# A change to a kernel

A Trainium2 kernel in raw Bass. Each change is traced through the code before it is run; then its result is given, and at the end why.

## The inputs

The reference program's inputs, by name, type and shape:

~~~text
x: float32 [8, 256, 512]
ctx_2048: float32 [8, 256, 512]
L0_xattn_Wq: float32 [512, 512]
L0_xattn_bq: float32 [512]
L0_xattn_Wkv: float32 [512, 1024]
L0_xattn_bkv: float32 [1024]
L0_xattn_Wp: float32 [512, 512]
L0_xattn_bp: float32 [512]
L0_ffn_w_gating: float32 [2, 512, 2048]
L0_ffn_w_linear: float32 [2048, 512]
~~~

## The kernel

This version passes the check below. Parts that the changes do not touch are left out, as marked.

~~~python
import concourse.bass as bass
from concourse import mybir
from contextlib import ExitStack
import math
FP32 = mybir.dt.float32
BF16 = mybir.dt.bfloat16
FP16 = mybir.dt.float16
FP8 = mybir.dt.float8e4
U8 = mybir.dt.uint8
U16 = mybir.dt.uint16
ALU = mybir.AluOpType
ACT = mybir.ActivationFunctionType
AX_X = mybir.AxisListType.X
P = 128
T = 2048
D = 512
H = 16
HD = D // H
NT = T // P
DC = D // P
F = 2048
BANK = 512
PARTS = 3
GROUP = 4
NG = H // GROUP
RING = 6
UNITS = T // BANK
PBUF = 4
HB = H // 2
ROUND = 12582912.0
LN255 = math.log(255.0)
SCALE = float(1.0 / math.sqrt(HD))
EPS = 1e-5
E4M3_SHIFT = float(2 ** 20)
E4M3_LEAST = 24576.0
def wait(eng, sem, value):
    if isinstance(value, int) and value <= 0:
        return
    eng.wait_ge(sem, value)
def carry(eng, passed):
    eng.sem_inc(passed, 1)
def projections(nc, x2, c2, A_Wq, A_bq, A_Wkv, A_bkv, keep):
    k3T, vint, vsum, vscale, qint, stats, ident, identb = keep
    ctx = ExitStack()
    with ctx:
        sb = lambda name, shape, dt: ctx.enter_context(nc.sbuf_tensor(name, shape, dt))
        pb = lambda name: ctx.enter_context(nc.psum_tensor(name, [P, BANK], FP32))
        sem = lambda name: ctx.enter_context(nc.semaphore(name))
# ... lines 49 to 79 left out
        ps_kT = [ctx.enter_context(nc.psum_tensor(f"ps_kT{i}", [P, HB, P], BF16)) for i in range(2)]
        k_cols = k3T[:, :, :].rearrange("p h (c r e) -> p h c r e", r=P, e=2)
        s_wkv, s_wq, s_bias = sem("wkv_in"), sem("wq_in"), sem("biases_in")
        s_ctx = [sem(f"ctx_in{i}") for i in range(2)]
        s_x = [sem(f"x_in{i}") for i in range(2)]
# ... lines 85 to 101 left out
        s_stat, s_qkept, s_passed = sem("q_stats"), sem("q_scale_kept"), sem("passed")
        with nc.Block() as block:
# ... lines 104 to 123 left out
            def _(pool):
                nc.gpsimd.memset(ident[:, :], 0.0).then_inc(s_ident0, 1)
                pool.wait_ge(s_ident0, 1)
                nc.gpsimd.affine_select(out=ident[:, :], in_=ident[:, :], compare_op=ALU.not_equal, fill=1.0,
                                        base=0, pattern=[[-1, P]], channel_multiplier=1).then_inc(s_ident, 1)
                pool.wait_ge(s_ident, 1)
                nc.gpsimd.tensor_copy(identb[:, :], ident[:, :]).then_inc(s_identb, 1)
                nc.gpsimd.memset(ones[:, :], 1.0).then_inc(s_ones, 1)
            @block.scalar
            def _(act):
                act.dma_start(Wkv[:, :, :], A_Wkv.rearrange("(c p) n -> p c n", p=P)).then_inc(s_wkv, 16)
                act.dma_start(bk[:, :], A_bkv[0:D].partition_broadcast(P)).then_inc(s_bias, 16)
                act.dma_start(bv[:, :], A_bkv[D:2 * D].partition_broadcast(P)).then_inc(s_bias, 16)
                act.dma_start(bq[:, :], A_bq.partition_broadcast(P)).then_inc(s_bias, 16)
                def k_columns(i, n, p):
                    c = i if p == 0 else i - 1
                    for b in range(2):
                        act.wait_ge(s_kT_ps, n * 2 + b + 1)
                        out = k_cols[0:PARTS * HD, b * HB:(b + 1) * HB, bass.ds(c, 1), :, p]
                        nc.scalar.copy(out.rearrange("p h c r -> p h (c r)"), ps_kT[b][0:PARTS * HD, :, :]).then_inc(s_k3T, 1)
# ... lines 144 to 170 left out
                def k_transposes(n, p):
                    pe.wait_ge(s_klo, n + 1)
                    for b in range(2):
                        wait(pe, s_k3T, n * 2 - 1 + b)
                        for h in range(HB):
                            last = nc.tensor.transpose(ps_kT[b][0:PARTS * HD, h, :],
                                                       krep[:, p, b * HB + h, :, :].rearrange("t a d -> t (a d)"), identb[:, :])
                        last.then_inc(s_kT_ps, 1)
                def q_product(n, p):
                    pe.wait_ge(s_xT, n + 1)
                    wait(pe, s_qf, n)
                    for c in range(DC):
                        last = nc.tensor.matmul(ps_q[:, :], xT[:, p, c, :], Wq[:, c, :],
                                                start=(c == 0), stop=(c == DC - 1))
                    last.then_inc(s_q_ps, 1)
# ... lines 186 to 230 left out
            def _(dve):
                dve.wait_ge(s_bias, 48)
                nc.vector.tensor_scalar(bq[:, :], bq[:, :], SCALE, None, ALU.mult).then_inc(s_bq, 1)
                dve.wait_ge(s_bq, 1)
                def q_quantise(n, p):
                    qflat = qf[:, :, :].rearrange("p h d -> p (h d)")
                    dve.wait_ge(s_q_ps, n + 1)
                    nc.vector.scalar_tensor_tensor(out=qflat, in0=ps_q[:, :], scalar=SCALE, in1=bq[:, :],
                                                   op0=ALU.mult, op1=ALU.add).then_inc(s_qf, 1)
                    dve.wait_ge(s_qf, n + 1)
                    nc.vector.tensor_reduce(qmax[:, :], qf[:, :, :], axis=AX_X, op=ALU.max,
                                            apply_absolute_value=True).then_inc(s_qmax, 1)
                    dve.wait_ge(s_qmax, n + 1)
                    nc.vector.tensor_scalar(qscale[:, :], qmax[:, :], 1.0 / 127.0, 1e-8, ALU.mult, ALU.max).then_inc(s_qscale, 1)
                    dve.wait_ge(s_qscale, n + 1)
                    nc.vector.reciprocal(qrecip[:, :], qscale[:, :]).then_inc(s_qrecip, 1)
# ... lines 247 to 251 left out
                    nc.vector.tensor_scalar(qint[:, bass.ds(n * D, D)], qflat, ROUND, -ROUND,
                                            ALU.add, ALU.add).then_inc(s_qint, 1)
                    dve.wait_ge(s_qint, n + 1)
                    dve.wait_ge(s_qkept, n + 1)
                def body(i, n, p):
# ... lines 257 to 261 left out
                    dve.wait_ge(s_mv, n + 1)
                    nc.vector.tensor_scalar(mv[:, 1:2], mv[:, 1:2], EPS, None, ALU.add).then_inc(s_var, 1)
                    dve.wait_ge(s_std, n + 1)
                    nc.vector.reciprocal(rstd[:, :], std[:, :]).then_inc(s_rstd, 1)
# ... lines 266 to 273 left out
                    wait(dve, s_klo, n)
                    nc.vector.tensor_tensor(kflat, ps_k[:, :], bk[:, :], ALU.add).then_inc(s_kf, 1)
                    dve.wait_ge(s_kf, n + 1)
                    nc.vector.tensor_reduce(kmax[:, :], kf[:, :, :], axis=AX_X, op=ALU.max,
                                            apply_absolute_value=True).then_inc(s_kmax, 1)
                    dve.wait_ge(s_kmax, n + 1)
                    nc.vector.tensor_scalar(kscale[:, :], kmax[:, :], 1.0 / 127.0, 1e-8, ALU.mult, ALU.max).then_inc(s_kscale, 1)
                    dve.wait_ge(s_kscale, n + 1)
                    nc.vector.reciprocal(krecip[:, :], kscale[:, :]).then_inc(s_krecip, 1)
# ... lines 283 to 285 left out
                    dve.wait_ge(s_kdiv, n + 1)
                    nc.vector.tensor_scalar(kflat, kflat, ROUND, -ROUND, ALU.add, ALU.add).then_inc(s_kround, 1)
                    dve.wait_ge(s_kround, n + 1)
                    nc.vector.tensor_tensor(kf[:, :, :], kf[:, :, :], kscale[:, :].unsqueeze(2).broadcast_to([P, H, HD]),
                                            ALU.mult).then_inc(s_kval, 1)
                    dve.wait_ge(s_v_ps, n + 1)
                    nc.vector.tensor_tensor(Vf[:, bass.ds(n, 1), :].rearrange("p a d -> p (a d)"), ps_v[:, :],
                                            bv[:, :], ALU.add).then_inc(s_vf, 1)
                    dve.wait_ge(s_khi, n + 1)
                    nc.vector.tensor_tensor(kf[:, :, :], kf[:, :, :], krep[:, p, :, 0, :], ALU.subtract).then_inc(s_krest, 1)
# ... lines 296 to 312 left out
                nc.vector.tensor_reduce(vm4[:, :], ps_ctxT[:, :].rearrange("p (c t) -> p c t", c=DC),
                                        axis=AX_X, op=ALU.max).then_inc(s_vm4, 1)
                dve.wait_ge(s_vm4, 1)
                nc.vector.tensor_scalar(vscale[:, :], vm4[:, :], 1.0 / 127.0, 1e-8, ALU.mult, ALU.max).then_inc(s_vs, 1)
                dve.wait_ge(s_vs, 1)
                nc.vector.reciprocal(vr4[:, :], vscale[:, :]).then_inc(s_vr, 1)
# ... lines 319 to 321 left out
                dve.wait_ge(s_vrow, 1)
                nc.vector.tensor_tensor(Vf[:, :, :], Vf[:, :, :], ps_xT[:, :].unsqueeze(1).broadcast_to([P, NT, D]),
                                        ALU.mult).then_inc(s_vdiv, 1)
                dve.wait_ge(s_vdiv, 1)
                nc.vector.tensor_scalar(vint[:, :, :], Vf[:, :, :], ROUND, -ROUND, ALU.add, ALU.add).then_inc(s_vint, 1)
                dve.wait_ge(s_vint, 1)
                v4 = vint[:, :, :].rearrange("p (b a) d -> p b a d", a=4)
                nc.vector.tensor_tensor(vsum[:, :, :], v4[:, :, 0, :], v4[:, :, 1, :], ALU.add).then_inc(s_vpair, 1)
                dve.wait_ge(s_vpair, 1)
                nc.vector.tensor_tensor(vsum[:, :, :], vsum[:, :, :], v4[:, :, 2, :], ALU.add).then_inc(s_vpair, 1)
                dve.wait_ge(s_vpair, 2)
                nc.vector.tensor_tensor(vsum[:, :, :], vsum[:, :, :], v4[:, :, 3, :], ALU.add).then_inc(s_vsum, 1)
                dve.wait_ge(s_vsum, 1)
def attention(nc, x2, A_Wp, A_bp, A_wg, A_wl, x1_d, wg_d, wl_d, keep, x1_mv):
    k3T, vint, vsum, vscale, qint, stats, ident, identb = keep
    WG = 2 * D * F // P // NT
    WL = F * D // P // NT
    WC = WG + WL
# ... lines 340 to 344 left out
    with ctx:
        sb = lambda name, shape, dt: ctx.enter_context(nc.sbuf_tensor(name, shape, dt))
        sem = lambda name: ctx.enter_context(nc.semaphore(name))
        prob = sb("prob", [P, PBUF, T], U8)
        probT = sb("probT", [P, 2, NT, GROUP, P], FP16)
        qrep = sb("qrep", [P, H, PARTS, HD], BF16)
        q3T = sb("q3T", [P, H, P], BF16)
        Wp = sb("Wp", [P, DC, D], FP32)
        bp = sb("bp", [P, D], FP32)
        xres = sb("xres", [P, D], FP32)
        x1 = sb("x1", [P, D], FP32)
        attn = sb("attn", [P, DC, P], FP32)
        attnT = sb("attnT", [P, DC, P], FP32)
        rsum = sb("rsum", [P, H, HD], FP32)
        minus = sb("minus", [P, P], FP16)
        qs_act = sb("qs_act", [P, H], FP32)
        qs_dve = sb("qs_dve", [P, 2, H], FP32)
        max2 = sb("max2", [P, 2, 2], FP32)
        junk2 = sb("junk2", [P, 2, 2], FP32)
        bias = sb("bias", [P, 4], FP32)
        halves = sb("halves", [P, H, 2], FP32)
        total = sb("total", [P, H], FP32)
        rtotal = sb("rtotal", [P, H], FP32)
        bn = sb("bn2", [P, 6], FP32)
        mv = sb("mv2", [P, 2], FP32)
        w_neg = sb("w_neg", [P, WC], FP32)
        w_in = sb("w_in", [P, WC], FP32)
        w_sig = sb("w_sig", [P, WC], FP32)
        w_out = sb("w_out", [P, WC], BF16)
        ps = ctx.enter_context(nc.psum_tensor("scores", [P, RING * BANK], FP32))
        pm = ctx.enter_context(nc.psum_tensor("misc", [P, BANK], FP32))
        pt = ctx.enter_context(nc.psum_tensor("transposed", [P, NT // 2, P], BF16))
        pq = pm[:, :].bitcast(BF16).rearrange("p (h t) -> p h t", h=HB)
        pairs = prob[:, :, :].rearrange("p b k -> p (b k)").bitcast(BF16).rearrange("p (b c r) -> p b c r", b=PBUF, r=P)
        words = probT[:, :, :, :, :].rearrange("p g k j q -> p (g k j q)").bitcast(U16).rearrange(
            "p (g c e j q) -> p g c e j q", g=2, e=2, j=GROUP, q=P)
        s_scores = sem("scores_ready")
        s_max, s_bias = sem("half_max"), sem("bias_ready")
        s_exp = sem("exp_written")
        s_pT, s_probT = sem("prob_transposed_in_psum"), sem("prob_words_ready")
        s_qrep, s_qT, s_q3T = sem("q_repeated"), sem("q_transposed_in_psum"), sem("q_transposed")
        s_qsa, s_qsd = sem("q_scales_act"), sem("q_scales_dve")
        s_pv, s_attn = sem("pv_in_psum"), sem("attn_copied")
        s_total, s_rtotal, s_rsum = sem("softmax_sums"), sem("softmax_recips"), sem("recips_spread")
        s_R, s_attnT = sem("recip_rows_in_psum"), sem("attn_normalised")
        s_proj, s_x1 = sem("projection_in_psum"), sem("x1_ready")
        s_xres, s_xb, s_x1out = sem("x_in_again"), sem("x_biased"), sem("x1_stored")
        s_bn, s_mv, s_kept = sem("bn2_done"), sem("mean_var2"), sem("moments_kept")
        s_wabs = sem("w_abs")
        s_win, s_wsig, s_wsum, s_wr, s_wout = (sem("w_loaded"), sem("w_sigma"), sem("w_summed"),
                                               sem("w_rounded"), sem("w_stored"))
        s_Wp, s_bp, s_const, s_passed = sem("Wp_in"), sem("bp_in"), sem("constants"), sem("passed_b")
        def tile_loop(eng, body):
            body(0, True)
            with eng.Fori(1, NT) as t:
                body(t, False)
        def bank_free(unit):
            if unit >= RING:
                return 0, (unit - RING) // 2 + 1
            before = max(v for v in range(H * UNITS) if v % RING == unit % RING)
            return 1, before // 2 + 1
        with nc.Block() as block:
            @block.sync
            def _(sp):
                sp.dma_start(Wp[:, :, :], A_Wp.rearrange("(c p) n -> p c n", p=P)).then_inc(s_Wp, 16)
                sp.dma_start(bp[:, :], A_bp.partition_broadcast(P)).then_inc(s_bp, 16)
                def body(t, first):
                    if not first:
                        sp.wait_ge(s_x1, t)
                        carry(sp, s_passed)
                    sp.dma_start(xres[:, :], x2[bass.ds(t * P, P), :]).then_inc(s_xres, 16)
                tile_loop(sp, body)
            @block.gpsimd
            def _(pool):
                nc.gpsimd.memset(minus[:, :], -1024.0).then_inc(s_const, 1)
                def q_repeat(t):
                    src = qint[:, bass.ds(t * D, D)].rearrange("p (h d) -> p h d", h=H)
                    nc.gpsimd.tensor_copy(qrep[:, :, :, :], src.unsqueeze(2).broadcast_to([P, H, PARTS, HD])).then_inc(s_qrep, 1)
                q_repeat(0)
                pool.wait_ge(s_bp, 16)
                def spread(t):
                    pool.wait_ge(s_rtotal, t * NG + NG)
                    carry(pool, s_passed)
                    nc.gpsimd.tensor_copy(rsum[:, :, :], rtotal[:, :].unsqueeze(2).broadcast_to([P, H, HD])).then_inc(s_rsum, 1)
                    pool.wait_ge(s_xres, 16 * (t + 1))
                    nc.gpsimd.tensor_tensor(xres[:, :], xres[:, :], bp[:, :], ALU.add).then_inc(s_xb, 1)
                def store(t):
                    pool.wait_ge(s_x1, t + 1)
                    pool.dma_start(x1_d[bass.ds(t * P, P), :], x1[:, :]).then_inc(s_x1out, 16)
                    pool.wait_ge(s_x1out, (t + 1) * 16)
                def body(t, first):
                    wait(pool, s_wsum, t)
                    pool.dma_start(w_in[:, 0:WG], wg_flat[bass.ds(t, 1), :, :].rearrange("a p c -> p (a c)")).then_inc(s_win, 16)
                    pool.dma_start(w_in[:, WG:WC], wl_flat[bass.ds(t, 1), :, :].rearrange("a p c -> p (a c)")).then_inc(s_win, 16)
                    pool.wait_ge(s_qT, t * 2 + 2)
                    carry(pool, s_passed)
                    q_repeat(t + 1)
                    if not first:
                        spread(t - 1)
                    pool.wait_ge(s_win, t * 32 + 32)
                    carry(pool, s_passed)
                    nc.gpsimd.tensor_scalar(w_sig[:, :], w_in[:, :], E4M3_SHIFT, 0.0, ALU.mult, ALU.max).then_inc(s_wabs, 1)
                    nc.gpsimd.tensor_scalar(w_neg[:, :], w_in[:, :], -E4M3_SHIFT, 0.0, ALU.mult, ALU.max).then_inc(s_wabs, 1)
                    pool.wait_ge(s_wabs, t * 3 + 2)
                    nc.gpsimd.tensor_tensor(w_sig[:, :], w_sig[:, :], w_neg[:, :], ALU.add).then_inc(s_wabs, 1)
                    pool.wait_ge(s_wabs, t * 3 + 3)
                    carry(pool, s_passed)
                    nc.gpsimd.tensor_scalar(w_sig[:, :], w_sig[:, :], E4M3_LEAST, None, ALU.max).then_inc(s_wsig, 1)
                    pool.wait_ge(s_wsig, t + 1)
                    nc.gpsimd.tensor_tensor(w_in[:, :], w_in[:, :], w_sig[:, :], ALU.add).then_inc(s_wsum, 1)
                    pool.wait_ge(s_wsum, t + 1)
                    wait(pool, s_wout, t * 32)
# ... lines 457 to 459 left out
                    pool.dma_start(wld_flat[bass.ds(t, 1), :, :].rearrange("a p c -> p (a c)"), w_out[:, WG:WC]).then_inc(s_wout, 16)
                    if not first:
                        store(t - 1)
                tile_loop(pool, body)
                spread(NT - 1)
                store(NT - 1)
                pool.wait_ge(s_x1out, 16 * NT)
                pool.wait_ge(s_wout, 32 * NT)
            @block.tensor
            def _(pe):
                def pv_part(t, g, c):
                    if c == 0:
                        pe.wait_ge(s_probT, t * H + (g + 1) * GROUP)
                    nc.tensor.matmul(pm[:, 0:P], vsum[:, c, g * P:(g + 1) * P], minus[:, :], start=(c == 0), stop=False,
                                     skip_group_check=True)
                    for kb in range(4 * c, 4 * c + 4):
                        for j in range(GROUP):
                            last = nc.tensor.matmul(pm[j * HD:(j + 1) * HD, 0:P],
                                                    vint[:, kb, g * P + j * HD:g * P + (j + 1) * HD],
                                                    probT[:, g % 2, kb, j, :], start=False,
                                                    stop=(kb == NT - 1), skip_group_check=True)
                    if c == 3:
                        last.then_inc(s_pv, 1)
                def recip_rows(t):
                    pe.wait_ge(s_rsum, t + 1)
                    pe.wait_ge(s_attn, t * NG + NG)
                    for g in range(NG):
                        last = nc.tensor.matmul(pm[:, g * P:(g + 1) * P],
                                                rsum[:, g * GROUP:(g + 1) * GROUP, :].rearrange("p h d -> p (h d)"),
                                                ident[:, :], start=True, stop=True)
                    last.then_inc(s_R, 1)
                def project(t, c):
                    if c == 0:
                        pe.wait_ge(s_attnT, t + 1)
                    last = nc.tensor.matmul(pm[:, :], attnT[:, c, :], Wp[:, c, :], start=(c == 0), stop=(c == DC - 1),
                                            skip_group_check=True)
                    if c == DC - 1:
                        last.then_inc(s_proj, 1)
                def q_transposes(t, b):
                    pe.wait_ge(s_qrep, t + 1)
                    for h in range(HB):
                        last = nc.tensor.transpose(pq[0:PARTS * HD, h, :],
                                                   qrep[:, b * HB + h, :, :].rearrange("t a d -> t (a d)"), identb[:, :])
                    last.then_inc(s_qT, 1)
                def prob_transposes(t, h):
                    pe.wait_ge(s_exp, t * (2 * H) + 2 * (h + 1))
                    wait(pe, s_probT, t * H + h)
                    for c in range(NT // 2):
                        last = nc.tensor.transpose(pt[:, c, :], pairs[:, h % PBUF, c, :], identb[:, :])
                    last.then_inc(s_pT, 1)
                def jobs(h, t, first):
                    if h == 0:
                        if not first:
                            pe.wait_ge(s_attn, t * NG - 1)
                        q_transposes(t, 1)
                    if not first:
                        if h in (2, 3):
                            if h == 2:
                                pe.wait_ge(s_q3T, t * 2 + 2)
                            pv_part(t - 1, 3, 2 * h - 4)
                            pv_part(t - 1, 3, 2 * h - 3)
                        if h == 5:
                            recip_rows(t - 1)
                        if h in (8, 9):
                            if h == 8:
                                pe.wait_ge(s_attn, t * NG + 1)
                            project(t - 1, 2 * h - 16)
                            project(t - 1, 2 * h - 15)
                    for g, at in ((0, 6), (1, 10), (2, 14)):
                        if h in (at, at + 1):
                            if h == at and g == 0:
                                if first:
                                    pe.wait_ge(s_q3T, 2)
                                else:
                                    pe.wait_ge(s_attnT, t)
                            if h == at and g == 1:
                                if first:
                                    pe.wait_ge(s_attn, 1)
                                else:
                                    pe.wait_ge(s_x1, t)
                            if h == at and g == 2:
                                pe.wait_ge(s_q3T, t * 2 + 3)
                            pv_part(t, g, 2 * (h - at))
                            pv_part(t, g, 2 * (h - at) + 1)
                    if h == 12:
                        pe.wait_ge(s_attn, t * NG + 2)
                        q_transposes(t + 1, 0)
                def body(t, first):
                    for h in range(H):
                        if h % HB == 0:
                            pe.wait_ge(s_q3T, t * 2 + h // HB + 1)
                        for u in range(UNITS):
                            unit = h * UNITS + u
                            back, halves_done = bank_free(unit)
                            if not (first and back):
                                pe.wait_ge(s_exp, (t - back) * (2 * H) + halves_done)
                            b = unit % RING
                            nc.tensor.matmul(ps[:, b * BANK:(b + 1) * BANK], q3T[0:PARTS * HD, h, :],
                                             k3T[0:PARTS * HD, h, u * BANK:(u + 1) * BANK],
                                             start=True, stop=True).then_inc(s_scores, 1)
                            if u == 1:
                                if h >= 2:
                                    prob_transposes(t, h - 2)
                                elif not first:
                                    prob_transposes(t - 1, H + h - 2)
                        jobs(h, t, first)
                pe.wait_ge(s_const, 1)
                pe.wait_ge(s_Wp, 16)
                q_transposes(0, 0)
                tile_loop(pe, body)
                last = NT - 1
                prob_transposes(last, H - 2)
                prob_transposes(last, H - 1)
                pe.wait_ge(s_attn, last * NG + 3)
                for c in range(4):
                    pv_part(last, 3, c)
                recip_rows(last)
# ... lines 577 to 579 left out
            def _(dve):
                def totals(t, g):
                    hs = slice(g * GROUP, (g + 1) * GROUP)
                    dve.wait_ge(s_exp, t * (2 * H) + 2 * GROUP * (g + 1))
                    if g == 0:
                        wait(dve, s_rsum, t)
                    nc.vector.tensor_tensor(total[:, hs], halves[:, hs, 0], halves[:, hs, 1], ALU.add).then_inc(s_total, 1)
                    dve.wait_ge(s_total, t * NG + g + 1)
                    nc.vector.reciprocal(rtotal[:, hs], total[:, hs]).then_inc(s_rtotal, 1)
                def split_words(t, h):
                    g, j = h // GROUP, h % GROUP
                    dve.wait_ge(s_pT, t * H + h + 1)
                    wait(dve, s_pv, t * NG + g - 1)
                    src = pt[:, :, :].rearrange("p c q -> p (c q)").bitcast(U16).rearrange("p (c q) -> p c q", q=P)
                    nc.vector.tensor_scalar(words[:, g % 2, :, 0, j, :], src, 0xFF, 0x6400,
                                            ALU.bitwise_and, ALU.bitwise_or)
                    nc.vector.tensor_scalar(words[:, g % 2, :, 1, j, :], src, 8, 0x6400,
                                            ALU.logical_shift_right, ALU.bitwise_or).then_inc(s_probT, 1)
                def normalise(t):
                    dve.wait_ge(s_R, t + 1)
                    nc.vector.tensor_tensor(attnT[:, :, :], attn[:, :, :], pm[:, :].rearrange("p (c t) -> p c t", c=DC),
                                            ALU.mult).then_inc(s_attnT, 1)
                def residual(t):
                    dve.wait_ge(s_proj, t + 1)
                    dve.wait_ge(s_xb, t + 1)
                    nc.vector.tensor_tensor(x1[:, :], pm[:, :], xres[:, :], ALU.add).then_inc(s_x1, 1)
                    dve.wait_ge(s_x1, t + 1)
                    nc.vector.bn_stats(bn[:, :], x1[:, :]).then_inc(s_bn, 1)
                def moments(t):
                    dve.wait_ge(s_bn, t + 1)
                    carry(dve, s_passed)
                    nc.vector.bn_aggr(mv[:, :], bn[:, :]).then_inc(s_mv, 1)
                    dve.wait_ge(s_mv, t + 1)
                    nc.vector.tensor_copy(x1_mv[:, bass.ds(t, 1), :].rearrange("p a m -> p (a m)"), mv[:, :]).then_inc(s_kept, 1)
                def body(t, first):
                    wait(dve, s_bias, t * H)
                    nc.vector.tensor_copy(qs_dve[:, :, :], stats[:, bass.ds(t, 1), 1:3, :].rearrange("p a s h -> p (a s) h")).then_inc(s_qsd, 1)
                    for h in range(H):
                        for half in range(2):
                            unit = h * UNITS + 2 * half
                            b = unit % RING
                            dve.wait_ge(s_scores, t * (H * UNITS) + unit + 2)
                            nc.vector.tensor_reduce(max2[:, h % 2, half:half + 1], ps[:, b * BANK:(b + 2) * BANK],
                                                    axis=AX_X, op=ALU.max).then_inc(s_max, 1)
                            if half == 0:
                                if h >= 2:
                                    split_words(t, h - 2)
                                elif not first:
                                    split_words(t - 1, H + h - 2)
                        if h == 0:
                            dve.wait_ge(s_qsd, t + 1)
                        dve.wait_ge(s_max, t * (2 * H) + 2 * (h + 1))
                        back = t * (2 * H) + 2 * (h - 3)
                        wait(dve, s_exp, back)
                        carry(dve, s_passed)
                        nc.vector.tensor_tensor_reduce(out=junk2[:, h % 2, :], in0=max2[:, h % 2, :],
                                                       in1=qs_dve[:, 1, h:h + 1].broadcast_to([P, 2]),
                                                       scale=qs_dve[:, 0, h:h + 1], scalar=3.0e38, op0=ALU.add, op1=ALU.min,
                                                       accum_out=bias[:, h % 4:h % 4 + 1]).then_inc(s_bias, 1)
                        if not first:
                            if h == 2:
                                totals(t - 1, 3)
                            if h == 5:
                                normalise(t - 1)
                            if h == 9:
                                residual(t - 1)
                            if h == 10:
                                moments(t - 1)
                        if h in (6, 10, 14):
                            totals(t, (h - 6) // 4)
                tile_loop(dve, body)
                last = NT - 1
                split_words(last, H - 2)
                split_words(last, H - 1)
                totals(last, 3)
                normalise(last)
                residual(last)
                moments(last)
                dve.wait_ge(s_kept, NT)
            @block.scalar
            def _(act):
                def q_columns(t, b):
                    act.wait_ge(s_qT, t * 2 + b + 1)
                    nc.scalar.copy(q3T[0:PARTS * HD, b * HB:(b + 1) * HB, :], pq[0:PARTS * HD, :, :]).then_inc(s_q3T, 1)
                def scaled(t, g):
                    act.wait_ge(s_pv, t * NG + g + 1)
                    if g == 0:
                        wait(act, s_attnT, t)
                    nc.scalar.activation(attn[:, g, :], pm[:, 0:P], ACT.Copy, scale=vscale[:, g:g + 1]).then_inc(s_attn, 1)
                def body(t, first):
                    wait(act, s_exp, t * (2 * H))
                    nc.scalar.copy(qs_act[:, :], stats[:, bass.ds(t, 1), 0, :].rearrange("p a h -> p (a h)")).then_inc(s_qsa, 1)
                    act.wait_ge(s_qsa, t + 1)
                    for h in range(H):
                        act.wait_ge(s_bias, t * H + h + 1)
                        wait(act, s_pT, t * H + h - PBUF + 1)
                        if h % GROUP == 0:
                            wait(act, s_total, (t - 1) * NG + h // GROUP + 1)
                        for half in range(2):
                            b = (h * UNITS + 2 * half) % RING
                            nc.scalar.activation(prob[:, h % PBUF, half * 2 * BANK:(half + 1) * 2 * BANK],
                                                 ps[:, b * BANK:(b + 2) * BANK], ACT.Exp,
                                                 bias=bias[:, h % 4:h % 4 + 1], scale=qs_act[:, h:h + 1],
                                                 accum_out=halves[:, h, half:half + 1]).then_inc(s_exp, 1)
                        if not first and h == 3:
                            scaled(t - 1, 3)
                        if h in (7, 11, 15):
                            scaled(t, (h - 7) // 4)
                        if h == 0:
                            q_columns(t, 1)
                        if h == 12:
                            q_columns(t + 1, 0)
                q_columns(0, 0)
                tile_loop(act, body)
                scaled(NT - 1, 3)
def ffn(nc, x1_d, wg_d, wl_d, out2, x1_mv, identb):
    TC = BANK
    NC = T // TC
    TT = TC // P
    HT = F // P
    PIECES = HT // 2
    LAG = 3
    ctx = ExitStack()
    with ctx:
        sb = lambda name, shape, dt: ctx.enter_context(nc.sbuf_tensor(name, shape, dt))
        pb = lambda name: ctx.enter_context(nc.psum_tensor(name, [P, BANK], FP32))
        sem = lambda name: ctx.enter_context(nc.semaphore(name))
# ... lines 707 to 726 left out
        y_ps = [ps_o[i][:, 0:D // 2].bitcast(BF16).rearrange("p (c t) -> p c t", c=DC) for i in range(TT)]
        s_w = [sem(f"weights_in{i}") for i in range(PIECES)]
        s_yT_ps, s_yT = sem("y_transposed_in_psum"), sem("y_transposed")
        s_x1 = [sem(f"x1_in{i}") for i in range(NC)]
# ... lines 731 to 737 left out
        with nc.Block() as block:
            def store(sp, c):
                sp.wait_ge(s_of, TT * (c + 1))
                sp.dma_start(out2[c * TC:(c + 1) * TC, :].rearrange("(a p) d -> p a d", p=P), of[:, :, :]).then_inc(s_store, 16)
            @block.sync
            def _(sp):
                for c in range(NC):
                    sp.dma_start(x1[:, c * TT:(c + 1) * TT, :],
                                 x1_d[c * TC:(c + 1) * TC, :].rearrange("(a p) d -> p a d", p=P)).then_inc(s_x1[c], 16)
                for c in range(NC - 1):
                    store(sp, c)
                store(sp, NC - 1)
                sp.wait_ge(s_store, 16 * NC)
            @block.scalar
            def _(act):
# ... lines 753 to 761 left out
                for t in range(NT):
                    act.wait_ge(s_yT_ps, t + 1)
                    nc.scalar.copy(yT[:, :, t * P:(t + 1) * P], y_ps[t % 4]).then_inc(s_yT, 1)
                def body(c, first):
                    for h in range(HT):
                        n = c * HT + h
# ... lines 768 to 782 left out
            def _(dve):
                nc.vector.tensor_scalar(x1_mv[:, :, 1], x1_mv[:, :, 1], EPS, None, ALU.add).then_inc(s_var, 1)
                dve.wait_ge(s_std, 1)
                nc.vector.reciprocal(rstd[:, :], std[:, :]).then_inc(s_rstd, 1)
                dve.wait_ge(s_rstd, 1)
                for t in range(NT):
# ... lines 789 to 795 left out
                    nc.vector.tensor_copy(y16[:, t % 2, :], y8[:, t % 2, :]).then_inc(s_y16, 1)
                def body(c, first, par=None):
                    for h in range(HT):
                        n = c * HT + h
# ... lines 800 to 807 left out
                        nc.vector.tensor_scalar(sig[:, b, :], act_b[:, b, :], -E4M3_SHIFT, E4M3_LEAST,
                                                ALU.mult, ALU.max).then_inc(s_sig, 1)
                        dve.wait_ge(s_sig, 2 * n + 1)
                        nc.vector.scalar_tensor_tensor(out=sig[:, b, :], in0=act_b[:, b, :], scalar=E4M3_SHIFT,
                                                       in1=sig[:, b, :], op0=ALU.mult, op1=ALU.max).then_inc(s_sig, 1)
                        dve.wait_ge(s_sig, 2 * n + 2)
                        nc.vector.tensor_tensor(summed[:, b, :], act_b[:, b, :], sig[:, b, :], ALU.add).then_inc(s_sum, 1)
                    for a in range(TT):
                        dve.wait_ge(s_ob, c * TT + a + 1)
                        if a == 0:
                            wait(dve, s_store, c * 16)
                        nc.vector.tensor_tensor(of[:, a, :], ob[:, a, :], x1[:, c * TT + a, :], ALU.add).then_inc(s_of, 1)
                for c in range(NC):
                    body(c, c == 0, c % 2)
            @block.gpsimd
            def _(pool):
                def body(c, first):
                    for h in range(HT):
                        n = c * HT + h
                        pool.wait_ge(s_sum, n + 1)
                        wait(pool, s_lin, n - 3)
                        nc.gpsimd.tensor_tensor(hid[:, h % 4, :], summed[:, h % 2, :], sig[:, h % 2, :], ALU.subtract).then_inc(s_hid, 1)
                body(0, True)
                for c in range(1, NC):
                    body(c, False)
            @block.tensor
            def _(pe):
                def linear(c, h):
# ... lines 836 to 845 left out
                    else:
                        pe.wait_ge(s_o, (c + 1) * TT)
                        pe.sem_inc(s_lin, 1)
                def body(c, first):
                    for h in range(HT):
                        n = c * HT + h
# ... lines 852 to 878 left out
def build(nc, A_x, A_ctx, A_Wq, A_bq, A_Wkv, A_bkv, A_Wp, A_bp, A_wg, A_wl, out):
# ... lines 880 to 882 left out
    x1_d = nc.dram_tensor("x1_scratch", (T, D), FP32, kind="Internal").ap()
    wg_d = nc.dram_tensor("wg_scratch", (2, D, F), BF16, kind="Internal").ap()
    wl_d = nc.dram_tensor("wl_scratch", (F, D), BF16, kind="Internal").ap()
    with nc.sbuf_tensor("x1_mv", [P, NT, 2], FP32) as x1_mv, nc.sbuf_tensor("identb", [P, P], BF16) as identb:
      ctx = ExitStack()
      with ctx:
        sb = lambda name, shape, dt: ctx.enter_context(nc.sbuf_tensor(name, shape, dt))
# ... lines 890 to 899 left out
        s_pad = ctx.enter_context(nc.semaphore("pad_cleared"))
        with nc.Block() as block:
            @block.vector
            def _(dve):
                nc.vector.memset(keep[4][:, NT * D:], 0.0).then_inc(s_pad, 1)
                dve.wait_ge(s_pad, 1)
# ... lines 906 to 908 left out
_INS = ['x', 'ctx_2048', 'L0_xattn_Wq', 'L0_xattn_bq', 'L0_xattn_Wkv', 'L0_xattn_bkv', 'L0_xattn_Wp', 'L0_xattn_bp',
        'L0_ffn_w_gating', 'L0_ffn_w_linear']
def kernel(**inputs):
# ... lines 912 to 917 left out
    for name in _INS:
        a = _np.ascontiguousarray(inputs[name])
        arrays[f"in_{name}_dram"] = a
        args.append(nc.dram_tensor(f"in_{name}_dram", a.shape, _mybir.dt.from_np(a.dtype), kind="ExternalInput").ap())
    args.append(nc.dram_tensor("out_0_dram", (8, 256, 512), _mybir.dt.float32, kind="ExternalOutput").ap())
# ... lines 923 to 926 left out
~~~

## The check

Each version is built for the chip and then run in the instruction-level simulator with its race detector on. The run must end, and the outputs must be finite and agree with the reference within bounds. A version can fail by a data race, a semaphore race, a deadlock, NaN or inf, wrong values, a read of memory that it has not written, or a refusal by the build. The simulator fills memory that was never written with NaN and refuses most reads of bytes that still belong to an earlier tile.

## Change 1, to the kernel above

~~~diff
--- before.py
+++ after.py
@@ -25,8 +25,10 @@
 NG = H // GROUP
 RING = 6
 UNITS = T // BANK
+PIECES = ((0, 2), (2, 1), (3, 1))
 PBUF = 4
 HB = H // 2
+SHARED = tuple(h for h in range(H) if h % 4 != 3)
 ROUND = 12582912.0
 LN255 = math.log(255.0)
 SCALE = float(1.0 / math.sqrt(HD))
@@ -359,8 +361,8 @@
         minus = sb("minus", [P, P], FP16)
         qs_act = sb("qs_act", [P, H], FP32)
         qs_dve = sb("qs_dve", [P, 2, H], FP32)
-        max2 = sb("max2", [P, 2, 2], FP32)
-        junk2 = sb("junk2", [P, 2, 2], FP32)
+        max3 = sb("max3", [P, 2, len(PIECES)], FP32)
+        junk3 = sb("junk3", [P, 2, len(PIECES)], FP32)
         bias = sb("bias", [P, 4], FP32)
         halves = sb("halves", [P, H, 2], FP32)
         total = sb("total", [P, H], FP32)
@@ -376,12 +378,15 @@
         pt = ctx.enter_context(nc.psum_tensor("transposed", [P, NT // 2, P], BF16))
         pq = pm[:, :].bitcast(BF16).rearrange("p (h t) -> p h t", h=HB)
         pairs = prob[:, :, :].rearrange("p b k -> p (b k)").bitcast(BF16).rearrange("p (b c r) -> p b c r", b=PBUF, r=P)
+        upper_bytes = pt[:, :, :].rearrange("p c q -> p (c q)").bitcast(U8).rearrange("p (c q e) -> p c q e", q=P, e=2)[:, :, :, 1]
+        words16 = probT[:, :, :, :, :].rearrange("p g (c e) j q -> p g c e j q", e=2)
         words = probT[:, :, :, :, :].rearrange("p g k j q -> p (g k j q)").bitcast(U16).rearrange(
             "p (g c e j q) -> p g c e j q", g=2, e=2, j=GROUP, q=P)
         s_scores = sem("scores_ready")
         s_max, s_bias = sem("half_max"), sem("bias_ready")
         s_exp = sem("exp_written")
         s_pT, s_probT = sem("prob_transposed_in_psum"), sem("prob_words_ready")
+        s_upper = sem("upper_words_ready")
         s_qrep, s_qT, s_q3T = sem("q_repeated"), sem("q_transposed_in_psum"), sem("q_transposed")
         s_qsa, s_qsd = sem("q_scales_act"), sem("q_scales_dve")
         s_pv, s_attn = sem("pv_in_psum"), sem("attn_copied")
@@ -557,11 +562,10 @@
                             nc.tensor.matmul(ps[:, b * BANK:(b + 1) * BANK], q3T[0:PARTS * HD, h, :],
                                              k3T[0:PARTS * HD, h, u * BANK:(u + 1) * BANK],
                                              start=True, stop=True).then_inc(s_scores, 1)
-                            if u == 1:
-                                if h >= 2:
-                                    prob_transposes(t, h - 2)
-                                elif not first:
-                                    prob_transposes(t - 1, H + h - 2)
+                        if h >= 2:
+                            prob_transposes(t, h - 2)
+                        elif not first:
+                            prob_transposes(t - 1, H + h - 2)
                         jobs(h, t, first)
                 pe.wait_ge(s_const, 1)
                 pe.wait_ge(s_Wp, 16)
@@ -591,10 +595,14 @@
                     dve.wait_ge(s_pT, t * H + h + 1)
                     wait(dve, s_pv, t * NG + g - 1)
                     src = pt[:, :, :].rearrange("p c q -> p (c q)").bitcast(U16).rearrange("p (c q) -> p c q", q=P)
-                    nc.vector.tensor_scalar(words[:, g % 2, :, 0, j, :], src, 0xFF, 0x6400,
-                                            ALU.bitwise_and, ALU.bitwise_or)
-                    nc.vector.tensor_scalar(words[:, g % 2, :, 1, j, :], src, 8, 0x6400,
-                                            ALU.logical_shift_right, ALU.bitwise_or).then_inc(s_probT, 1)
+                    if h in SHARED:
+                        dve.wait_ge(s_upper, t * len(SHARED) + SHARED.index(h) + 1)
+                    last = nc.vector.tensor_scalar(words[:, g % 2, :, 0, j, :], src, 0xFF, 0x6400,
+                                                   ALU.bitwise_and, ALU.bitwise_or)
+                    if h not in SHARED:
+                        last = nc.vector.tensor_scalar(words[:, g % 2, :, 1, j, :], src, 8, 0x6400,
+                                                       ALU.logical_shift_right, ALU.bitwise_or)
+                    last.then_inc(s_probT, 1)
                 def normalise(t):
                     dve.wait_ge(s_R, t + 1)
                     nc.vector.tensor_tensor(attnT[:, :, :], attn[:, :, :], pm[:, :].rearrange("p (c t) -> p c t", c=DC),
@@ -615,40 +623,38 @@
                     wait(dve, s_bias, t * H)
                     nc.vector.tensor_copy(qs_dve[:, :, :], stats[:, bass.ds(t, 1), 1:3, :].rearrange("p a s h -> p (a s) h")).then_inc(s_qsd, 1)
                     for h in range(H):
-                        for half in range(2):
-                            unit = h * UNITS + 2 * half
-                            b = unit % RING
-                            dve.wait_ge(s_scores, t * (H * UNITS) + unit + 2)
-                            nc.vector.tensor_reduce(max2[:, h % 2, half:half + 1], ps[:, b * BANK:(b + 2) * BANK],
-                                                    axis=AX_X, op=ALU.max).then_inc(s_max, 1)
-                            if half == 0:
-                                if h >= 2:
-                                    split_words(t, h - 2)
-                                elif not first:
-                                    split_words(t - 1, H + h - 2)
-                        if h == 0:
-                            dve.wait_ge(s_qsd, t + 1)
-                        dve.wait_ge(s_max, t * (2 * H) + 2 * (h + 1))
-                        back = t * (2 * H) + 2 * (h - 3)
-                        wait(dve, s_exp, back)
-                        carry(dve, s_passed)
-                        nc.vector.tensor_tensor_reduce(out=junk2[:, h % 2, :], in0=max2[:, h % 2, :],
-                                                       in1=qs_dve[:, 1, h:h + 1].broadcast_to([P, 2]),
-                                                       scale=qs_dve[:, 0, h:h + 1], scalar=3.0e38, op0=ALU.add, op1=ALU.min,
-                                                       accum_out=bias[:, h % 4:h % 4 + 1]).then_inc(s_bias, 1)
+                        if h >= 3:
+                            split_words(t, h - 3)
+                        elif not first:
+                            split_words(t - 1, H + h - 3)
                         if not first:
                             if h == 2:
                                 totals(t - 1, 3)
-                            if h == 5:
+                            if h == 6:
                                 normalise(t - 1)
-                            if h == 9:
+                            if h == 10:
                                 residual(t - 1)
-                            if h == 10:
+                            if h == 11:
                                 moments(t - 1)
                         if h in (6, 10, 14):
                             totals(t, (h - 6) // 4)
+                        for i, (u, n) in enumerate(PIECES):
+                            b = (h * UNITS + u) % RING
+                            dve.wait_ge(s_scores, t * (H * UNITS) + h * UNITS + u + n)
+                            nc.vector.tensor_reduce(max3[:, h % 2, i:i + 1], ps[:, b * BANK:(b + n) * BANK],
+                                                    axis=AX_X, op=ALU.max).then_inc(s_max, 1)
+                        if h == 0:
+                            dve.wait_ge(s_qsd, t + 1)
+                        dve.wait_ge(s_max, (t * H + h + 1) * len(PIECES))
+                        wait(dve, s_exp, t * (2 * H) + 2 * (h - 3))
+                        carry(dve, s_passed)
+                        nc.vector.tensor_tensor_reduce(out=junk3[:, h % 2, :], in0=max3[:, h % 2, :],
+                                                       in1=qs_dve[:, 1, h:h + 1].broadcast_to([P, len(PIECES)]),
+                                                       scale=qs_dve[:, 0, h:h + 1], scalar=3.0e38, op0=ALU.add, op1=ALU.min,
+                                                       accum_out=bias[:, h % 4:h % 4 + 1]).then_inc(s_bias, 1)
                 tile_loop(dve, body)
                 last = NT - 1
+                split_words(last, H - 3)
                 split_words(last, H - 2)
                 split_words(last, H - 1)
                 totals(last, 3)
@@ -661,6 +667,13 @@
                 def q_columns(t, b):
                     act.wait_ge(s_qT, t * 2 + b + 1)
                     nc.scalar.copy(q3T[0:PARTS * HD, b * HB:(b + 1) * HB, :], pq[0:PARTS * HD, :, :]).then_inc(s_q3T, 1)
+                def upper_words(t, h):
+                    if h not in SHARED:
+                        return
+                    g, j = h // GROUP, h % GROUP
+                    act.wait_ge(s_pT, t * H + h + 1)
+                    wait(act, s_pv, t * NG + g - 1)
+                    nc.scalar.activation(words16[:, g % 2, :, 1, j, :], upper_bytes, ACT.Copy, bias=1024.0).then_inc(s_upper, 1)
                 def scaled(t, g):
                     act.wait_ge(s_pv, t * NG + g + 1)
                     if g == 0:
@@ -681,16 +694,22 @@
                                                  ps[:, b * BANK:(b + 2) * BANK], ACT.Exp,
                                                  bias=bias[:, h % 4:h % 4 + 1], scale=qs_act[:, h:h + 1],
                                                  accum_out=halves[:, h, half:half + 1]).then_inc(s_exp, 1)
-                        if not first and h == 3:
-                            scaled(t - 1, 3)
-                        if h in (7, 11, 15):
-                            scaled(t, (h - 7) // 4)
-                        if h == 0:
-                            q_columns(t, 1)
-                        if h == 12:
-                            q_columns(t + 1, 0)
+                            if half == 0:
+                                if not first and h == 3:
+                                    scaled(t - 1, 3)
+                                if h in (7, 11, 15):
+                                    scaled(t, (h - 7) // 4)
+                                if h == 0:
+                                    q_columns(t, 1)
+                                if h == 12:
+                                    q_columns(t + 1, 0)
+                        if h >= 1:
+                            upper_words(t, h - 1)
+                        elif not first:
+                            upper_words(t - 1, H - 1)
                 q_columns(0, 0)
                 tile_loop(act, body)
+                upper_words(NT - 1, H - 1)
                 scaled(NT - 1, 3)
 def ffn(nc, x1_d, wg_d, wl_d, out2, x1_mv, identb):
     TC = BANK
~~~

### Trace

1. The hunks in order.
- Constants: `PIECES = ((0, 2), (2, 1), (3, 1))` and `SHARED` (h % 4 != 3, twelve heads).
- SBUF: `max2`, `junk2` [P,2,2] become `max3`, `junk3` [P,2,3].
- Views `upper_bytes` (U8 over `pt`) and `words16` (over `probT`); semaphore `s_upper`.
- PE: `prob_transposes(h-2)` moves behind all four score units.
- DVE `split_words`: odd words only for unshared heads, with a wait on `s_upper`.
- DVE body: split lags three heads, normalise/residual/moments move to 6/10/11, three maxima replace two, and an extra epilogue split appears.
- ACT: `upper_words`; `scaled` and `q_columns` move between the halves; `upper_words` calls follow.

2. Do the names clash? `ffn` binds its own `PIECES = HT // 2` as a local, so its semaphore list keeps its count. `max2` and `junk2` have no printed reader left. The two buffers grow by 16 bytes per partition together, and one semaphore is added.

3. Is `upper_bytes` a legal ACT operand? `pt` is [P,8,128] BF16, 2048 bytes: one bank. As U8 it splits into c=8, q=128, e=2, and e=1 is the upper byte of each word, shape [P,8,128]. The Trainium skill's PSUM page lets ScalarE read any dtype at a multiple of its element size, so an odd byte address is allowed. The output is FP16 in SBUF, so the narrow PSUM write rule does not apply.

4. Are the values right? `probT` [P,2,16,4,128] splits its 16 into c=8, e=2, the same order as `words`. Copy with bias 1024.0 gives 1024+v for v in 0..255. FP16 has step 1 there, and its bits are 0x6400|v, exactly what the removed shift-and-or made. The `minus` product still cancels the offset. The bias is an immediate float, which the ScalarE page lists as a form of the operand.

5. Can PE read odd words before ACT writes them? `pv_part` waits for `s_probT`. For h=0, DVE waits `s_upper >= t*12+1` before its even-word write, and only that write increments `s_probT`. Index check: h=4 gives SHARED.index 3, wait 4; h=14 gives 11, wait 12; next tile's h=0 waits 13. ACT issues 0,1,2,4,... in that order. The counts match.

6. Do ACT and DVE collide in the `pt` bank? For shared heads DVE reads only after `s_upper`, an increment attached to the ACT instruction. For heads 3,7,11,15 ACT returns early. PE rewrites `pt` only after `s_probT >= t*H+h`. ACT's next read waits for the transpose after that, so accesses are a chain PE, ACT, DVE, PE. This also orders all `probT` writes between ACT and DVE.

7. Is the `probT` half free for ACT? `wait(act, s_pv, t*NG+g-1)`: h=8 waits t*4+1, pv of group 0 from buffer 0; h=4 waits t*4, pv(t-1,3) from buffer 1; h=0 waits t*4-1, pv(t-1,2). Each is the last reader of that half. At t=0 the nonpositive values are skipped.

8. Maxima: unit 4h has banks b=0,4,2,... so (0,2) ends by bank 5. Units 2 and 3 are single banks. Waits are 4h+2, 4h+3, 4h+4, each with its units done, and PE's next unit is in another bank. `s_max` waits 3(tH+h+1), three increments per head. For the reuse of `max3[h%2]` at h >= 2: unit 4h+1 itself waited for exp 2h-2, which needed bias h-2, so the old read is over. At h=0 of a later tile unit 61's exp, 31, covers head 14. The broadcast width is 3, and all three elements are written.

9. Score banks: from unit 6 on, units 4h,4h+1 wait for exp 2h-2 and units 4h+2,4h+3 for 2h-1. Exp follows bias, which follows the maxima, so both readers are finished.

10. Does the steady loop deadlock? ACT after exps of h waits for transposes(h-1), in PE body h+1. That needs scores h+1 (exp 2h+1, issued), and `s_probT` for split(h-2). DVE does this split first in body h+1, and it needs upper(h-2), issued after exps h-1. It closes provided jobs(h) needs nothing later. For h=5: split(2) first, upper(2) after exps 3, transposes(2) in body 4.

11. Jobs, one by one, t>0. jobs(0): `s_attn` t*4-1 is in ACT head 15 of t-1. jobs(2): q columns from ACT head 0; split(t-1,15) is now the first thing in DVE body 2, and transposes(15) were in PE body 1. jobs(5): scaled(t-1,3) from head 3, and `s_rsum` from totals in DVE body 2. jobs(6): normalise in DVE body 6 before the maxima, fed by jobs(5). jobs(8): scaled(t,0), head 7. jobs(10): split(7) and residual at the front of DVE body 10, fed by project in jobs(9). jobs(12): head 11. jobs(14): q columns of head 12 and split(11). None lies ahead of its waiter.

12. The moved ACT work now blocks half 1. Head 3, after half 0, waits for pv from jobs(3): scores 3 need exp 5 only, transposes(1) need split(0), which needs upper(0) after head 1. Head 7 needs jobs(7), with split(4) and upper(4) after head 5. Head 11 needs scores up to exp 21. Head 12 waits for jobs(12): its scores need exp 23, head 11's first half. Head 15 needs jobs(15): split(12), upper(12) after head 13. Head 0 needs jobs(0): scores need exp 32 of t-1, and split(t-1,13) comes first in DVE body 0. No cycle arises.

13. Totals now precede bias: h=6 needs exp 8, h=10 exp 16, h=14 exp 24, all past. ACT at h=12 waits for totals(t-1,3), done at DVE h=2.

14. `pm`: normalise finishes before jobs(6) writes, through `s_attnT`; residual before jobs(10), through `s_x1`; the ACT copies at heads 0 and 12 before jobs(2) and jobs(14), through `s_q3T`. Moving q columns also keeps `q3T` safe: the write of heads 8-15 follows bias 0, hence the previous tile's products.

15. Epilogue: DVE splits 13, 14, 15. Upper(13) was after head 14 and upper(14) after head 15, waiting for PE's epilogue transpose 14, which needs split(13). The final `upper_words(NT-1, 15)` returns. Lines 577 to 579 are left out; the printed order is consistent.

16. Weighing: no fault was found. The riskiest access is ACT's read of `pt` with its write into `probT`; `dve.wait_ge(s_upper, ...)` before the increment of `s_probT` closes it. The residual doubt is how the builder treats the U8 view. The forecast is a pass.

Verdict before the run: it passes the check (chance of passing: 85 in 100).

### Result

The version passed the check.

## Why change 1 passed

A near version failed with a data race:

~~~text
PsumBankConflict: PSUM bank conflict (core 0): DVE READ(transposed) and the earlier Activation READ(transposed) both use PSUM bank 7, partitions 0-31, and nothing orders them: the earlier instruction is Activation instruction #124 and engine DVE is only synchronized with Activation instructions through #122.
Prior Instruction I-3067 : ACT Activation wait:S[prob_transposed_in_psum]>=1 out=[dt.float16@probT_set+512:[[16384, 128], [1024, 8], [1, 128]]] in=[dt.uint8@transposed_set+1:[[2048, 128], [2, 1024]], 1024, 1, 0] func=ActivationFunctionType.Copy  update:S[upper_words_ready]++1
[cut]
~~~

From that version to this one:

~~~diff
--- before.py
+++ after.py
@@ -476,5 +476,4 @@
                     if c == 0:
                         pe.wait_ge(s_probT, t * H + (g + 1) * GROUP)
-                        pe.wait_ge(s_upper, t * len(SHARED) + sum(h < (g + 1) * GROUP for h in SHARED))
                     nc.tensor.matmul(pm[:, 0:P], vsum[:, c, g * P:(g + 1) * P], minus[:, :], start=(c == 0), stop=False,
                                      skip_group_check=True)
@@ -511,8 +510,4 @@
                     pe.wait_ge(s_exp, t * (2 * H) + 2 * (h + 1))
                     wait(pe, s_probT, t * H + h)
-                    if h > 0 and h - 1 in SHARED:
-                        pe.wait_ge(s_upper, t * len(SHARED) + SHARED.index(h - 1) + 1)
-                    elif h == 0:
-                        wait(pe, s_upper, t * len(SHARED))
                     for c in range(NT // 2):
                         last = nc.tensor.transpose(pt[:, c, :], pairs[:, h % PBUF, c, :], identb[:, :])
@@ -601,4 +596,6 @@
                     wait(dve, s_pv, t * NG + g - 1)
                     src = pt[:, :, :].rearrange("p c q -> p (c q)").bitcast(U16).rearrange("p (c q) -> p c q", q=P)
+                    if h in SHARED:
+                        dve.wait_ge(s_upper, t * len(SHARED) + SHARED.index(h) + 1)
                     last = nc.vector.tensor_scalar(words[:, g % 2, :, 0, j, :], src, 0xFF, 0x6400,
                                                    ALU.bitwise_and, ALU.bitwise_or)
~~~

The easiest place to break was the bank that holds `pt`. For a head in `SHARED`, `upper_words` on ACT and `split_words` on DVE both become ready on the same `s_pT` count, and both read that bank. What keeps them apart is `dve.wait_ge(s_upper, t * len(SHARED) + SHARED.index(h) + 1)`, placed before the first `tensor_scalar` in `split_words`. ACT's increment sits on the reading activation itself, so DVE starts after that read.

The near version lacked this wait in `split_words`. Its message names DVE READ against Activation READ on PSUM bank 7, partitions 0-31, with DVE synchronized only through #122 while the earlier read is #124. The printed activation waits for `prob_transposed_in_psum` >= 1 and writes at `probT_set+512`, which is head 0 of tile 0, upper words.

The deciding rule is the message's and also the Trainium skill's PSUM page: two engines in one bank and quadrant must be ordered, two reads included. That page measured ScalarE read with VectorE read raising `PSUM_COLLISION`, mostly with wrong data. The near version on a chip: not run.

The same wait carries the order onward. `s_probT` is incremented after DVE has seen `s_upper`, so PE's rewrite of `pt` and its reads of `probT` follow ACT too.

The trace in hindsight. The forecast was right. Steps 5 and 6 decided it: the `s_upper` wait before DVE's read orders ACT, DVE and then PE. Recounted: `SHARED` has 12 heads; h=4 waits for 4, h=14 for 12 at t=0, and h=0 for t*12+1; exp counts 2h-2 and 2h-1 (from unit 6 on), and the lag-three splits agree with the code. Step 15 leaned partly on the left-out lines 577 to 579. Step 16 left open how the builder treats the U8 view; the pass settles that for the builder and simulator, as it does the deadlock question of steps 10 to 12.

To carry over. When half of a PSUM evacuation moves to a second engine, check that the two engines' reads of the bank are ordered against each other, since a shared wait on the producer leaves read against read open. Then check that the semaphore released to TensorE covers both readers.
